# A change to a kernel

A Trainium2 kernel in raw Bass. Each change is traced through the code before it is run; then its result is given, and at the end why.

## The inputs

The reference program's inputs, by name, type and shape:

~~~text
x: float32 [8, 256, 256]
ctx_1024: float32 [8, 256, 256]
g_xattn: float32 [2]
g_ffn: float32 [2]
L0_ffn_gate_w: float32 [32, 256]
L0_ffn_gate_bias: float32 [32]
L0_ffn_w_gate: float32 [32, 128, 256]
L0_ffn_w_up: float32 [32, 128, 256]
L0_ffn_w_down: float32 [32, 256, 128]
L0_ffn_sh_gate: float32 [256, 256]
L0_ffn_sh_up: float32 [256, 256]
L0_ffn_sh_down: float32 [256, 256]
L1_xattn_Wq: float32 [256, 256]
L1_xattn_bq: float32 [256]
L1_xattn_Wk: float32 [256, 256]
L1_xattn_bk: float32 [256]
L1_xattn_Wv: float32 [256, 256]
L1_xattn_bv: float32 [256]
L1_xattn_Wo: float32 [256, 256]
L1_xattn_bo: float32 [256]
L1_ffn_gate_w: float32 [2, 256]
L1_ffn_w1: float32 [2, 256, 1024]
L1_ffn_b1: float32 [2, 1024]
L1_ffn_w2: float32 [2, 1024, 256]
L1_ffn_b2: float32 [2, 256]
L1_ffn_sw1: float32 [256, 1024]
L1_ffn_sb1: float32 [1024]
L1_ffn_sw2: float32 [1024, 256]
L1_ffn_sb2: float32 [256]
~~~

## The kernel

This version passes the check below. Parts that the changes do not touch are left out, as marked.

~~~python
from contextlib import ExitStack
import concourse.bass as bass
from concourse import mybir
F32 = mybir.dt.float32
F16 = mybir.dt.float16
BF16 = mybir.dt.bfloat16
I32 = mybir.dt.int32
ALU = mybir.AluOpType
ACT = mybir.ActivationFunctionType
AX = mybir.AxisListType
ds = bass.ds
P = 128
B, S, D = 8, 256, 256
TOK = B * S
NT = TOK // P
KC = D // P
CH = 512
NC = TOK // CH
CT = CH // P
E, INNER, GROUPS, TOP_GROUPS, TOP_K = 32, 128, 8, 4, 8
# ... lines 21 to 24 left out
HEADS, DH, WINDOW = 16, 16, 64
SPAN = P + WINDOW
# ... lines 27 to 34 left out
QD = 2 * D
W1_COLS = BLOCKS * 2 * D
ATT_COLS = KC * (QD + QD + D + D)
REST = W1_COLS + ATT_COLS
PIECES = 16
PW = REST // PIECES
WS = 64.0
# ... lines 42 to 63 left out
        self.engine, self.sem, self.at = engine, sem, 0
    def inc(self, ins):
        ins.then_inc(self.sem, 1)
        self.at = self.at + 1
# ... lines 68 to 70 left out
def since(engine, sem, count):
    if not isinstance(count, int) or count > 0:
        engine.wait_ge(sem, count)
def flat(t):
    return t[:, :, :].rearrange("p a n -> p (a n)")
def one(a):
    return a.rearrange("p a n -> p (a n)")
def two_layers(nc, x, ctx_in, ctxT_in, wexp, wrest, rows_in, cols_in, out):
    st = ExitStack()
    with st:
# ... lines 81 to 113 left out
        wr_hi, wr_lo = big[:, 0:REST], big[:, REST:2 * REST]
        uT_hi, uT_lo, sT_hi, sT_lo = (
# ... lines 116 to 119 left out
        stage = sb("stage", [P, 4, D])
# ... lines 121 to 123 left out
        pc_raw = sb("pc_raw", [P, PW])
# ... lines 125 to 127 left out
        H_lo = sb("H_lo", [P, 4, CH], F16)
# ... lines 129 to 136 left out
        headsel = sb("headsel", [P, HEADS, P], BF16)
# ... lines 138 to 146 left out
        nmT = sb("nmT", [P, 2 * P], BF16)
# ... lines 148 to 172 left out
        tile_no, before, ones16 = wide[:, 0:8 * TILES], wide[:, 8 * TILES:8 * TILES + P], \
# ... lines 174 to 208 left out
        aT = act_s[:, :, :].bitcast(F16).rearrange("p a (s k n) -> p a s k n", s=2, k=KC)
# ... lines 210 to 223 left out
        tq = sT_hi[:, 0, :].bitcast(F32)
        tk = sT_hi[:, 1, :].bitcast(F32)
        HEAD = 2 * SPAN + WINDOW
        P_hi = [one(sT_lo)[:, n * 2 * HEAD:(n + 1) * 2 * HEAD] for n in range(4)]
        P_lo = [flat(ew_raw).bitcast(F16)[:, n * 2 * HEAD:(n + 1) * 2 * HEAD] for n in range(3)] + [qa[:, 2, 0:2 * HEAD]]
        def spans(t):
            return t.rearrange("p (h n) -> p h n", h=2)
        def both_spans(t):
            first = spans(t)
            return bass.AP(tensor=first.tensor, offset=first.offset,
                           ap=[first.ap[0], first.ap[1], [SPAN + WINDOW, 2], [1, SPAN]])
        qh = qa[:, 1, :]
        qs = [flat(H_hi)[:, 0:1024], qa[:, 0, :]]
# ... lines 237 to 244 stand in the diff
        cT_hi, cT_lo = cT[:, 0, :, :], cT[:, 1, :, :]
        cx = decs
        ctx_raw = flat(TM)
        A_Q = W1_COLS
        A_K = A_Q + KC * QD
        A_V = A_K + KC * QD
        A_O = A_V + KC * D
        ps = st.enter_context(nc.psum_tensor("ps", [P, 8, 512], F32))
        ps16 = [ps[:, n, :].bitcast(F16) for n in range(8)]
        HTt = [act_s[:, n, 2 * P:4 * P].bitcast(F16) for n in range(2)]
# ... lines 255 to 296 left out
        q_done, k_done, v_done = sem("q_done"), sem("k_done"), sem("v_done")
        tq_done, tk_done, qh_done, kh_done = sem("tq_done"), sem("tk_done"), sem("qh_done"), sem("kh_done")
        v_out, v_hi_done = sem("v_out"), sem("v_hi_done")
        q_ready, k_ready, v_ready = sem("q_ready"), sem("k_ready"), sem("v_ready")
        rows_done, max_done = sem("rows_done"), sem("max_done")
        nm_turned, nm_hi_done, nm_ready = sem("nm_turned"), sem("nm_hi_done"), sem("nm_ready")
        sT_done, exp_done = sem("sT_done"), sem("exp_done")
        p_hi_done, p_split, av_done, av_read = sem("p_hi_done"), sem("p_split"), sem("av_done"), sem("av_read")
        cx_ready, cx_turned, c_hi_done, c_split = sem("cx_ready"), sem("cx_turned"), sem("c_hi_done"), sem("c_split")
        o_done, x_added = sem("o_done"), sem("x_added")
# ... lines 307 to 309 left out
        floor_done, floor_added = sem("floor_done"), sem("floor_added")
        r2_hi_done, r2_lo_done, x3_stored = sem("r2_hi_done"), sem("r2_lo_done"), sem("x3_stored")
        GATED, RANKED, LISTED = 1, 2, 3
# ... lines 313 to 319 stand in the diff
        EVICT_AT = {8: 6, 9: 7}
        EARLY_ROWS = {(B - 2, 1): 0, (B - 2, 4): 1, (B - 2, 6): 2, (B - 1, 0): 3, (B - 1, 1): 4, (B - 1, 4): 5}
# ... lines 322 to 327 left out
        def rows_home(n):
            return (rows_st, 0) if n in (0, 1, 2, 4) else (stage, 1 if n == 6 else 0)
        def at_step(table, b, n):
            return table.get((b, n)) if isinstance(b, int) else None
        HALF = NT // 2
        EARLY = 4
# ... lines 334 to 339 stand in the diff
            return n if n < 2 else 5 + (n - 2) % 3
        def later(i):
            return not isinstance(i, int) or i > 0
# ... lines 343 to 352 left out
        def within(b):
            return not isinstance(b, int) or b < B
# ... lines 355 to 413 left out
        def _(pool):
# ... lines 415 to 428 left out
            for qt in range(2):
                v = maskb[:, qt, :].rearrange("p (h q) -> p h q", h=2)
                step.inc(nc.gpsimd.affine_select(out=v, in_=v, pattern=[[0, 2], [-1, SPAN]],
                                                 base=WINDOW * (1 + qt), channel_multiplier=1,
                                                 compare_op=ALU.is_ge, fill=NEG))
                step.wait()
                step.inc(nc.gpsimd.affine_select(out=v, in_=v, pattern=[[0, 2], [1, SPAN]],
                                                 base=WINDOW * (1 - qt), channel_multiplier=-1,
# ... lines 437 to 463 left out
            def rows_lo(n):
                pool.wait_ge(rows_hi_done, n + 1)
                nc.gpsimd.tensor_tensor(H16[:, 2 * n:2 * n + 2, D:2 * D], R[:, 2 * n:2 * n + 2, :],
                                        H16[:, 2 * n:2 * n + 2, 0:D], ALU.subtract).then_inc(rows_lo_done, 1)
            def set_lo(m):
                hi, lo = set_home(m)
                pool.wait_ge(raw_hi_done, m + 1)
                nc.gpsimd.tensor_tensor(lo, raw[m % RAWS], hi, ALU.subtract).then_inc(raw_split[m % RAWS], 1)
# ... lines 472 to 522 left out
            def fetch(b, g):
                if b:
                    pool.wait_ge(z_added, 16 * (b - 1) + 4 * g + 4)
                t = 2 * b + g // 2
                for k in range(4 * (g % 2), 4 * (g % 2) + 4):
                    nc.gpsimd.indirect_dma_start(
                        out=Z[:, (g // 2) * TOP_K + k, :], out_offset=None, in_=y_rows,
                        in_offset=bass.IndirectOffsetOnAxis(ap=slot_of[:, t * TOP_K + k:t * TOP_K + k + 1], axis=0))\
                        .then_inc(z_moved[g], 16)
            for q in range(BODY):
# ... lines 533 to 541 stand in the diff
                                        V2[par][:, :, 0:DH], ALU.subtract).then_inc(v_ready, 1)
            def add_bias(b):
                pool.wait_ge(turns[1].rows_ready, b + 1)
                xb = X[:, 2 * b:2 * b + 2, :]
                nc.gpsimd.tensor_tensor(xb, xb, tgb[:, 0, :].unsqueeze(1).broadcast_to([P, 2, D]), ALU.add)\
                    .then_inc(bias_added, 1)
            def rows2_lo(n):
                pool.wait_ge(r2_hi_done, n + 1)
                t, at = rows_home(n)
                nc.gpsimd.tensor_tensor(H2[:, n, :, D:2 * D], t[:, 2 * at:2 * at + 2, :],
# ... lines 552 to 585 stand in the diff
                pool.wait_ge(ctx_split, 2)
# ... lines 587 to 589 left out
                step.inc(nc.gpsimd.iota(lane2, pattern=[[1, P]], base=0, channel_multiplier=0,
                                        allow_small_or_imprecise_dtypes=True))
                step.inc(nc.gpsimd.iota(tok2_i, pattern=[[1, NT]], base=0, channel_multiplier=NT))
                step.inc(nc.gpsimd.iota(step_i, pattern=[[1, STEPS2]], base=-1, channel_multiplier=0))
                step.inc(nc.gpsimd.iota(tile2_i, pattern=[[1, 2 * STEPS2]], base=-2, channel_multiplier=0))
                step.wait()
                step.inc(nc.gpsimd.affine_select(out=before2, in_=before2, pattern=[[1, P]], base=0,
# ... lines 597 to 604 left out
            def add_bias2(c):
                pool.wait_ge(turns[2].rows_ready, 2 * c + 2)
                pool.wait_ge(floor_added, 1)
# ... lines 608 to 662 left out
        def _(act):
# ... lines 664 to 670 left out
            nc.scalar.activation(gw_hi[:, :], cols[:, C_GW:C_GW + KC * E], ACT.Copy, scale=WS).then_inc(gw_split, 1)
# ... lines 672 to 706 left out
            def hidden_hi(u):
                act.wait_ge(prod_done, u + 1)
                since(act, down_done, 1 + u % 2 if u >= 4 else 0)
                nc.scalar.activation(H_hi[:, u % 4, :], prod[:, u % 2, :], ACT.Copy).then_inc(H_hi_done, 1)
# ... lines 711 to 728 left out
            nc.scalar.activation(lg, ps[:, 7, :], ACT.Tanh, scale=0.5 / WS).then_inc(gate_tanh_done, 1)
# ... lines 730 to 744 left out
            def tile_turned(s, q):
                act.wait_ge(g_turned, s + 1)
                since(act, gu_done, s - 1)
                nc.scalar.activation(gT[:, q % 2, :], ps16[q % 2], ACT.Copy).then_inc(gt_done, 1)
            def tile_silu(s, q):
                act.wait_ge(gu_done, s + 1)
                since(act, tprod_done, s - 1)
                nc.scalar.activation(act_s[:, q % 2, 0:2 * P].rearrange("p (j n) -> p j n", j=2),
                                     ps[:, 2 + q % 2, :].rearrange("p (j w n) -> p j w n", j=2, w=2)[:, :, 0, :],
                                     ACT.Silu, scale=1.0 / WS).then_inc(tsilu_done, 1)
# ... lines 755 to 777 left out
            for n in range(2):
                nc.scalar.activation(one(uT_hi)[:, n * TOK:n * TOK + TOK], ctx_raw[:, n * TOK:n * TOK + TOK], ACT.Copy)\
# ... lines 780 to 782 left out
            def query(b):
# ... lines 784 to 804 stand in the diff
                    .then_inc(c_hi_done, 1)
            def values_hi(b, par):
                act.wait_ge(v_out, b + 1)
                since(act, av_done, 8 * b - 8)
                nc.scalar.activation(V2[par][:, :, 0:DH], vt.rearrange("p (n d) -> p n d", d=DH), ACT.Copy)\
                    .then_inc(v_hi_done, 1)
            def query_rows(b):
                act.wait_ge(shift_ready, b + 3)
                since(act, turns[1].turned, b)
                for h in range(2):
                    c = ds(2 * b + h, 1)
                    last = nc.scalar.activation(rows_st[:, h, :], one(X[:, c, :]), ACT.Identity, bias=shift[:, c],
                                                scale=rstd[:, c])
                last.then_inc(turns[1].rows_ready, 1)
            def rows2_hi(n):
                act.wait_ge(turns[2].rows_ready, n + 1)
                t, at = rows_home(n)
                nc.scalar.activation(H2[:, n, :, 0:D], t[:, 2 * at:2 * at + 2, :], ACT.Copy)\
                    .then_inc(r2_hi_done, 1)
            def probabilities_hi(b, n):
                act.wait_ge(exp_done, 8 * b + n + 1)
                since(act, av_done, 8 * b + n - 3)
                nc.scalar.activation(both_spans(P_hi[n % 4]), PT[:, n % 4, :, :].rearrange("p h (t q) -> p h t q", t=2),
                                     ACT.Copy).then_inc(p_hi_done, 1)
            def attend(b, par):
                for n in range(8):
                    act.wait_ge(sT_done, 8 * b + n + 1)
                    since(act, p_split, 8 * b + n - 3)
# ... lines 833 to 840 stand in the diff
                        query_turn_hi(b + 2, par)
                    k = at_step(EARLY_EVICT, b, n)
                    if k is not None:
                        rows2_hi(k)
                        turn_hi(turns[2], k, EARLY_BANK[k])
# ... lines 846 to 859 stand in the diff
            query_rows(0)
# ... lines 861 to 865 left out
            query_turn_hi(1, 1)
# ... lines 867 to 880 stand in the diff
                since(act, h_split, n - 1)
                if n < FIRST:
                    u = n % UB
                    nc.scalar.activation(act_s[:, n % 2, :], ps[:, n % 2, :], ACT.Relu,
                                         bias=cols[:, C_B1 + u:C_B1 + u + 1], scale=1.0 / WS).then_inc(relu_done, 1)
                else:
                    k, u = (n - FIRST) // UB, n % UB
                    act.wait_ge(route_step, BIASES)
                    nc.scalar.activation(act_s[:, n % 2, 0:SU], ps[:, n % 2, 0:SU], ACT.Relu,
                                         bias=bias2[:, k, u:u + 1], scale=1.0 / WS).then_inc(relu_done, 1)
# ... lines 891 to 905 left out
        def _(dve):
# ... lines 907 to 945 left out
            def even_rows(n):
                c = 2 * n
                nc.vector.tensor_scalar(R[:, c, :], X[:, c, :], mean[:, c:c + 1], rstd[:, c:c + 1],
                                        ALU.subtract, ALU.mult).then_inc(turns[0].rows_ready, 1)
# ... lines 950 to 992 left out
            nc.vector.scalar_tensor_tensor(gw_lo[:, :], cols[:, C_GW:C_GW + KC * E], WS, gw_hi[:, :], ALU.mult,
                                           ALU.subtract).then_inc(gw_split, 1)
# ... lines 995 to 1005 left out
            def turn_lo(t, n, bank):
                dve.wait_ge(t.hi_done, n + 1)
                cut = ds(n * 2 * P, 2 * P)
                nc.vector.tensor_tensor(hT_lo[:, :, cut], ps[:, bank, :].rearrange("p (k n) -> p k n", k=KC),
                                        hT_hi[:, :, cut], ALU.subtract).then_inc(t.lo_done, 1)
            def set_lo(m):
                hi, lo = set_home(m)
# ... lines 1013 to 1020 left out
            def piece_lo(n):
                dve.wait_ge(pc_hi_done, n + 1)
                w = slice(PIECE_ORDER[n] * PW, PIECE_ORDER[n] * PW + PW)
                nc.vector.scalar_tensor_tensor(wr_lo[:, w], piece_room[n], WS, wr_hi[:, w],
                                               ALU.mult, ALU.subtract).then_inc(pc_split, 1)
# ... lines 1026 to 1197 left out
            def more_constants():
# ... lines 1199 to 1206 left out
                nc.vector.tensor_tensor(gd_lo[:, :], gd[:, :], gd_hi[:, :], ALU.subtract).then_inc(gd_ready, 1)
# ... lines 1208 to 1231 left out
            def tile_hidden_lo(s, q):
                dve.wait_ge(th_hi_done, s + 1)
                nc.vector.tensor_tensor(H_lo[:, q % BODY, 0:2 * P], prod[:, q % 2, 0:2 * P],
                                        H_hi[:, q % BODY, 0:2 * P], ALU.subtract).then_inc(th_lo_done, 1)
# ... lines 1236 to 1282 left out
            for t in P_hi + P_lo[3:]:
                last = nc.vector.memset(spans(t)[:, :, SPAN:SPAN + WINDOW], 0.0)
            dve.wait_ge(pc_split, 3)
            last = nc.vector.memset(one(nm_parts.rearrange("p t j r -> p t (j r)")), 0.0)
            step.inc(last)
            step.wait()
            def split_queries(b, par):
                dve.wait_ge(qh_done, b + 1)
                since(dve, sT_done, 8 * b - 8)
                nc.vector.scalar_tensor_tensor(qs[par], qh, slotm[:, 0:1], tq, ALU.mult, ALU.add).then_inc(q_ready, 1)
            def values_out(b):
# ... lines 1294 to 1300 stand in the diff
                dve.wait_ge(rows_done, 8 * b + n + 1)
                a = 2
                o = nm[:, qt, :].rearrange("p (j g) -> p j g", j=4)[:, 2 * jp:2 * jp + 2, 2 * gp:2 * gp + 2]
                nc.vector.tensor_reduce(o, ps[:, a:a + 2, 0:2 * SPAN].rearrange("p a (g q) -> p a g q", g=2),
                                        AX.X, ALU.max, negate=True).then_inc(max_done, 1)
            def context_lo(b):
                dve.wait_ge(c_hi_done, b + 1)
                nc.vector.tensor_tensor(cT_lo, ps[:, context_bank(b), :].rearrange("p (k n) -> p k n", k=KC), cT_hi,
                                        ALU.subtract).then_inc(c_split, 1)
            def add_attention(b):
# ... lines 1311 to 1313 left out
                nc.vector.scalar_tensor_tensor(xb, ps[:, output_bank(b), :], tgw[:, 1:2], xb, ALU.mult, ALU.add)\
                    .then_inc(x_added, 1)
            def batch_stats(b):
                dve.wait_ge(x_added, b + 1)
                tile_stats(2 * b)
                return tile_stats(2 * b + 1)
            def half_context(b, half):
                dve.wait_ge(av_done, 8 * b + 4 * half + 4)
# ... lines 1322 to 1326 left out
                dve.wait_ge(av_read, 2 * b + half + 1)
# ... lines 1328 to 1334 left out
            def probabilities_lo(b, n):
                dve.wait_ge(p_hi_done, 8 * b + n + 1)
                nc.vector.tensor_tensor(both_spans(P_lo[n % 4]), PT[:, n % 4, :, :].rearrange("p h (t q) -> p h t q", t=2),
                                        both_spans(P_hi[n % 4]), ALU.subtract).then_inc(p_split, 1)
            def part_maxima(b):
# ... lines 1340 to 1342 left out
                step.inc(nc.vector.tensor_copy(nm_parts[:, :, :, 0:GRP], of_part))
                step.wait()
                nc.vector.tensor_tensor(nm_parts[:, :, :, GRP:2 * GRP], of_part, nm_parts[:, :, :, 0:GRP],
# ... lines 1346 to 1352 stand in the diff
                for k in range(4 * (g % 2), 4 * (g % 2) + 4):
                    done = 16 * b + (g // 2) * TOP_K + k
                    since(dve, z_added, done)
                    xt = one(X[:, t, :])
# ... lines 1357 to 1369 left out
            def query_turn_lo(b, par):
                dve.wait_ge(turns[1].hi_done, b + 1)
                nc.vector.tensor_tensor(aT[:, par, 1, :, :], ps[:, 5, :].rearrange("p (k n) -> p k n", k=KC),
                                        aT[:, par, 0, :, :], ALU.subtract).then_inc(turns[1].lo_done, 1)
            def attend(b, par):
                for n in range(8):
                    if within(b + 1):
                        maxima(b + 1, n)
                    if n == 7 and within(b + 1):
# ... lines 1379 to 1382 left out
                        probabilities_lo(b, n - 2)
                    if n == 2 and later(b):
# ... lines 1385 to 1390 stand in the diff
                        add_attention(b - 1)
                    if n == 5 and within(b + 2):
                        query_shift(b + 2)
                    if n == 6 and within(b + 2):
                        query_turn_lo(b + 2, par)
                    if n == 0 and not within(b + 2):
                        if within(b + 1):
# ... lines 1398 to 1405 left out
                    if k is not None:
                        turn_lo(turns[2], k, EARLY_BANK[k])
                if within(b + 1):
                    turn_maxima(b + 1)
                probabilities_lo(b, 6)
# ... lines 1411 to 1428 stand in the diff
            query_moments(0)
            values_out(0)
# ... lines 1431 to 1452 left out
            dve.wait_ge(pc_split, PIECES)
            for t in P_lo[:3]:
# ... lines 1455 to 1469 stand in the diff
                dve.wait_ge(bias2_added, c + 1)
                for t in range(CT):
# ... lines 1472 to 1627 left out
        def _(pe):
            def three(o, a_hi, a_lo, b_hi, b_lo, start, stop, **kw):
                nc.tensor.matmul(o, a_hi, b_hi, start=start, stop=False, **kw)
                nc.tensor.matmul(o, a_hi, b_lo, start=False, stop=False, **kw)
                return nc.tensor.matmul(o, a_lo, b_hi, start=False, stop=stop, **kw)
# ... lines 1633 to 1729 left out
            def tile_turn(s, q):
                pe.wait_ge(g_loaded[q], 32 * ((s - q) // BODY) + 32 if isinstance(s, int) else 8 * (s - q) + 32)
# ... lines 1732 to 1791 left out
            with pe.Fori(2, BODIES) as i:
# ... lines 1793 to 1798 left out
            tile_down(TPAIRS - 1, BODY - 1, offsets(BODY - 1))
# ... lines 1800 to 1827 stand in the diff
                return t.rearrange("p (g n) -> p g n", g=4)
            def score_rows(b, par, n):
                qt, gp, jp = n // 4, (n // 2) % 2, n % 2
                if n == 0:
                    pe.wait_ge(q_ready, b + 1)
                    pe.wait_ge(kh_done, b + 1)
                else:
                    pe.wait_ge(max_done, 8 * b + n)
                for jj in range(2):
                    nc.tensor.matmul(ps[:, 2 + jj, 0:2 * SPAN], identb[:, :], maskb[:, qt, :], start=True,
                                     stop=False, skip_group_check=True)
                for gg in range(2):
                    for jj in range(2):
                        sl = slice(32 * (2 * jp + jj), 32 * (2 * jp + jj) + 32)
# ... lines 1842 to 1854 stand in the diff
                    nc.tensor.matmul(ps[:, jj, 0:2 * SPAN].rearrange("p (t q) -> p t q", t=2), identb[:, :],
                                     maskb[:, :, 0:SPAN], start=True, stop=False, skip_group_check=True)
                for kt in range(2):
# ... lines 1858 to 1865 stand in the diff
                                                    stop=(k == 2), skip_group_check=True)
                last.then_inc(sT_done, 1)
            def values(b, par, n):
                g, jp = n // 2, n % 2
                pe.wait_ge(p_split, 8 * b + n + 1)
                if n % 4 == 0:
                    since(pe, av_read, 2 * b + n // 4)
                for jj in range(2):
                    h = 4 * g + 2 * jp + jj
                    w = slice((h % 8) * 2 * HV, (h % 8 + 1) * 2 * HV)
                    for qt in range(2):
                        for kt in range(2):
                            at = jj * HEAD + kt * SPAN + qt * P
                            for k, p in enumerate((P_hi, P_lo)):
                                last = nc.tensor.matmul(ps[:, 6 + qt, w], p[n % 4][:, at:at + P],
                                                        V2[par][:, kt * HEADS + h, :], start=(kt + k == 0),
                                                        stop=(kt + k == 2), skip_group_check=True)
                last.then_inc(av_done, 1)
            def turn_context(b):
                pe.wait_ge(cx_ready, 2 * b + 2)
                if isinstance(b, int) and b == B - 1:
                    pe.wait_ge(turns[2].lo_done, 6)
                for k in range(KC):
                    for qt in range(2):
                        last = nc.tensor.transpose(ps[:, context_bank(b), k * 2 * P + qt * P:k * 2 * P + qt * P + P],
                                                   cx[:, qt, k * P:k * P + P], ident[:, 0:P])
                last.then_inc(cx_turned, 1)
# ... lines 1893 to 1902 stand in the diff
                    for k in range(KC):
                        w = slice(A_O + k * D, A_O + k * D + D)
                        c = slice(qt * P, qt * P + P)
                        last = three(ps[:, output_bank(b), qt * D:qt * D + D], cT_hi[:, k, c], cT_lo[:, k, c], wr_hi[:, w],
                                     wr_lo[:, w], k == 0, k == KC - 1)
                last.then_inc(o_done, 1)
            def floor_rows():
                pe.wait_ge(gd_ready, 2)
                pe.wait_ge(pc_split, PIECES)
                for n in range(2 * UB):
                    w = slice((UB + n) * 2 * D + D, (UB + n + 1) * 2 * D)
                    f_hi, f_lo = (f[:, n:n + 1].broadcast_to([P, P]) for f in (floor_hi, floor_lo))
                    last = three(ps[:, 4, 0:D], f_hi, f_lo, wr_hi[:, w], wr_lo[:, w], n == 0, n == 2 * UB - 1)
                last.then_inc(floor_done, 1)
            def gates(n):
                for t in (2 * n, 2 * n + 1):
                    c = slice(t * P, t * P + P)
                    for k in range(KC):
                        last = three(ps[:, 2, t:t + 1], hT_hi[:, k, c], hT_lo[:, k, c], gd_hi[:, k:k + 1],
# ... lines 1922 to 1974 left out
            def second(n, at):
                pe.wait_ge(h_split, n + 1)
                u = n % UB
                if n < FIRST:
                    c = n // UB
                    if n == 0:
                        pe.wait_ge(x_added, B - 1)
                        pe.wait_ge(c_split, B - 1)
# ... lines 1983 to 1987 left out
                    tiles, bank, w_hi, w_lo = CT, 4 + 2 * (c % 2), wr_hi[:, w], wr_lo[:, w]
                else:
# ... lines 1990 to 1992 left out
                    tiles, bank = 2, 4 + k % 2
# ... lines 1994 to 2000 left out
            def first_hidden():
                pe.wait_ge(exp_done, 8 * B)
                hidden(0, None)
                hidden(1, None)
            def turn_maxima(b):
                pe.wait_ge(nm_hi_done, b + 1)
                since(pe, c_split, b - 1)
                if within(b + 1):
                    pe.wait_ge(turns[1].lo_done, b + 2)
# ... lines 2010 to 2016 stand in the diff
                pe.wait_ge(nm_ready, b + 1)
                pe.wait_ge(q_ready, b + 1)
                pe.wait_ge(k_ready, b + 1)
                for n in range(8):
# ... lines 2021 to 2029 stand in the diff
                    if 3 <= n < 7:
# ... lines 2031 to 2036 stand in the diff
                        t, at = rows_home(k)
                        turn(turns[2], k, at, EARLY_BANK[k], t)
                    if n == 6 and within(b + 2):
# ... lines 2040 to 2064 stand in the diff
            pe.wait_ge(tq_done, 1)
            for n in range(8):
# ... lines 2067 to 2081 stand in the diff
                if n + 2 == FIRST:
                    at = expert2()
                if n + 2 < LAST:
                    hidden(n + 2, at)
                for k in TURN_AT:
                    if n == TURN_AT[k]:
                        pe.wait_ge(turns[2].lo_done, k)
                        pe.wait_ge(c_split, B)
                        t, at = rows_home(k)
                        turn(turns[2], k, at, 3, t)
                if n == LOW_GATES:
                    pe.wait_ge(gd_ready, 1)
                    pe.wait_ge(x_added, B)
# ... lines 2095 to 2122 left out
        cut = slice(s * P, s * P + P)
# ... lines 2124 to 2156 left out
~~~

## The check

Each version is built for the chip and then run in the instruction-level simulator with its race detector on. The run must end, and the outputs must be finite and agree with the reference within bounds. A version can fail by a data race, a semaphore race, a deadlock, NaN or inf, wrong values, a read of memory that it has not written, or a refusal by the build. The simulator fills memory that was never written with NaN and refuses most reads of bytes that still belong to an earlier tile.

## Change 1, to the kernel above

~~~diff
--- before.py
+++ after.py
@@ -237,8 +237,9 @@
         nm_parts = pc_raw[:, 0:P].bitcast(BF16).rearrange("p (t j r) -> p t j r", t=2, j=4)
         GRP = HEADS // 4
         nm_sel = headsel[:, 0:GRP, :]
-        kh = [flat(H_lo)[:, n * 1024:n * 1024 + 1024] for n in range(2)]
-        kl = [flat(stage).bitcast(F16)[:, n * 1024:n * 1024 + 1024] for n in range(2)]
+        kh = [flat(H_lo)[:, n * 1024:n * 1024 + 1024] for n in range(2)] + [pc_raw[:, P:P + 512].bitcast(F16)]
+        kl = [flat(stage).bitcast(F16)[:, n * 1024:n * 1024 + 1024] for n in range(2)] + \
+            [one(headsel[:, 4:12, :]).bitcast(F16)]
         V2 = [flat(t)[:, 0:2 * HEADS * 2 * HV].rearrange("p (n d) -> p n d", d=2 * HV) for t in (ew_hi, ew_lo)]
         vt = prod[:, 1, :]
         cT = prod[:, 0, :].bitcast(F16).rearrange("p (s k n) -> p s k n", s=2, k=KC)
@@ -313,7 +314,6 @@
         SECOND, OFFS, HOT = 1, 2, NT + 3
         BIASES, LIST_OUT = HOT + 1, HOT + 2
         G_BASE, IN_BASE, ROWS_BASE = 32 * BODIES, 64 * B, 64
-        LOOPED = (B - 4) // 2 * 2
         GATES_AFTER, FIRST_UNITS = (3, 5), (5, 7)
         ROWS_AT = {6: 6, 7: 7}
         TURN_AT = {6: 7, 7: 8}
@@ -334,6 +334,14 @@
         FFN_EARLY = 12
         def context_bank(b):
             return 5 if within(b + 1) else 3
+        def key_banks(b):
+            return (2, 3) if b < 2 else (4, 4)
+        def query_banks(b):
+            return (0, 1) if b < 2 else (4, 5)
+        def value_bank(b):
+            return 4 if b == 0 else 5
+        def maxima_bank(b):
+            return 5 if b == 0 else 2
         def output_bank(b):
             return 4 if within(b + 1) else 2
         def turn_bank(n):
@@ -533,9 +541,9 @@
                 pool.wait_ge(y_stored[q], 16 * BODIES)
             for g in range(4):
                 fetch(0, g)
-            def keys_lo(b, par):
+            def keys_lo(b):
                 pool.wait_ge(kh_done, b + 1)
-                nc.gpsimd.tensor_tensor(kl[par], tk, kh[par], ALU.subtract).then_inc(k_ready, 1)
+                nc.gpsimd.tensor_tensor(kl[b % 3], tk, kh[b % 3], ALU.subtract).then_inc(k_ready, 1)
             def values_lo(b, par):
                 pool.wait_ge(v_hi_done, b + 1)
                 nc.gpsimd.tensor_tensor(V2[par][:, :, HV:HV + DH], vt.rearrange("p (n d) -> p n d", d=DH),
@@ -552,34 +560,37 @@
                                         H2[:, n, :, 0:D], ALU.subtract).then_inc(r2_lo_done, 1)
             def attend(b, par):
                 if b + 3 < B:
-                    for g in range(4):
-                        fetch(b + 3, g)
+                    fetch(b + 3, 0)
+                    fetch(b + 3, 1)
+                add_bias(b)
+                if b + 3 < B:
+                    fetch(b + 3, 2)
                 if b + 2 < B:
                     inverse_root(7 + b, 2 * b + 4, 2 * b + 6)
+                    keys_lo(b + 2)
                 if b == B - 2:
                     inverse_root(5 + B, 0, FIRST_TILES)
                 if b == B - 1:
                     inverse_root(6 + B, FIRST_TILES, FFN_EARLY)
-                add_bias(b)
+                if b + 1 < B:
+                    values_lo(b + 1, 1 - par)
+                if b + 3 < B:
+                    fetch(b + 3, 3)
                 if b >= B - 2:
                     for n in range(3):
                         rows2_lo(3 * (b - B + 2) + n)
-                if b + 2 < B:
-                    keys_lo(b + 2, par)
-                    values_lo(b + 2, par)
             fetch(1, 0)
             inverse_root(5, 0, 2)
             for g in range(1, 4):
                 fetch(1, g)
-            keys_lo(0, 0)
+            keys_lo(0)
             values_lo(0, 0)
             fetch(2, 0)
             fetch(2, 1)
             inverse_root(6, 2, 4)
             fetch(2, 2)
             fetch(2, 3)
-            keys_lo(1, 1)
-            values_lo(1, 1)
+            keys_lo(1)
             for b in range(B):
                 attend(b, b % 2)
             def routing_constants():
@@ -784,21 +795,24 @@
                 act.wait_ge(q_done, b + 1)
                 since(act, q_ready, b)
                 for g in range(4):
-                    last = nc.scalar.activation(tq[:, g * D:g * D + D], ps[:, g // 2, (g % 2) * D:(g % 2) * D + D],
+                    last = nc.scalar.activation(tq[:, g * D:g * D + D],
+                                                ps[:, query_banks(b)[g // 2], (g % 2) * D:(g % 2) * D + D],
                                                 ACT.Identity, bias=bq4[:, g:g + 1], scale=0.25 / WS)
                 last.then_inc(tq_done, 1)
                 act.wait_ge(tq_done, b + 1)
                 nc.scalar.activation(qh, tq, ACT.Copy).then_inc(qh_done, 1)
-            def key(b, par):
-                act.wait_ge(k_done, b + 1)
+            def key(b, half):
+                act.wait_ge(k_done, 2 * b + half + 1)
                 since(act, k_ready, b)
-                for g in range(4):
+                for g in (2 * half, 2 * half + 1):
                     last = nc.scalar.activation(tk[:, g * D:g * D + D],
-                                                ps[:, 2 + g // 2, (g % 2) * D:(g % 2) * D + D],
+                                                ps[:, key_banks(b)[half], (g % 2) * D:(g % 2) * D + D],
                                                 ACT.Identity, bias=bkc[:, g:g + 1], scale=1.0 / WS)
                 last.then_inc(tk_done, 1)
-                act.wait_ge(tk_done, b + 1)
-                nc.scalar.activation(kh[par], tk, ACT.Copy).then_inc(kh_done, 1)
+                if half:
+                    act.wait_ge(tk_done, 2 * b + 2)
+                    since(act, sT_done, 8 * b - 16)
+                    nc.scalar.activation(kh[b % 3], tk, ACT.Copy).then_inc(kh_done, 1)
             def context_hi(b):
                 act.wait_ge(cx_turned, b + 1)
                 nc.scalar.activation(cT_hi, ps[:, context_bank(b), :].rearrange("p (k n) -> p k n", k=KC), ACT.Copy)\
@@ -833,8 +847,14 @@
                     nc.scalar.activation(PT[:, n % 4, :, :], ps[:, 0:2, 0:2 * SPAN], ACT.Exp).then_inc(exp_done, 1)
                     if n >= 1:
                         probabilities_hi(b, n - 1)
+                    if n == 1 and within(b + 2):
+                        key(b + 2, 0)
                     if n == 2 and later(b):
                         context_hi(b - 1)
+                    if n == 3 and within(b + 2):
+                        key(b + 2, 1)
+                    if n == 4 and within(b + 1):
+                        values_hi(b + 1, 1 - par)
                     if n == 5 and within(b + 2):
                         query_rows(b + 2)
                     if n == 6 and within(b + 2):
@@ -846,14 +866,13 @@
                 probabilities_hi(b, 7)
                 if within(b + 2):
                     query(b + 2)
-                    key(b + 2, par)
-                    values_hi(b + 2, par)
             def query_turn_hi(b, par):
                 act.wait_ge(turns[1].turned, b + 1)
                 nc.scalar.activation(aT[:, par, 0, :, :], ps[:, 5, :].rearrange("p (k n) -> p k n", k=KC), ACT.Copy)\
                     .then_inc(turns[1].hi_done, 1)
             act.wait_ge(bias_rows, 1)
             key(0, 0)
+            key(0, 1)
             for n in range(4, 8):
                 piece_hi(n)
             values_hi(0, 0)
@@ -867,14 +886,10 @@
             for n in range(12, PIECES):
                 piece_hi(n)
             query(1)
+            key(1, 0)
             key(1, 1)
-            values_hi(1, 1)
             act.wait_ge(pc_split, PIECES)
-            attend(0, 0)
-            with act.Fori(0, LOOPED // 2) as i:
-                attend(2 * i + 1, 1)
-                attend(2 * i + 2, 0)
-            for b in range(LOOPED + 1, B):
+            for b in range(B):
                 attend(b, b % 2)
             def relu(n):
                 act.wait_ge(h_done, n + 1)
@@ -1294,7 +1309,7 @@
                 dve.wait_ge(v_done, b + 1)
                 since(dve, v_ready, b)
                 nc.vector.scalar_tensor_tensor(
-                    vt.rearrange("p (k n) -> p k n", k=2), ps[:, 4, :].rearrange("p (k n) -> p k n", k=2), 1.0 / WS,
+                    vt.rearrange("p (k n) -> p k n", k=2), ps[:, value_bank(b), :].rearrange("p (k n) -> p k n", k=2), 1.0 / WS,
                     rows[:, R_BV:R_BV + D].unsqueeze(1).broadcast_to([P, 2, D]), ALU.mult, ALU.add).then_inc(v_out, 1)
             def maxima(b, n):
                 qt, gp, jp = n // 4, (n // 2) % 2, n % 2
@@ -1346,7 +1361,7 @@
                                         ALU.subtract).then_inc(nm_hi_done, 1)
             def turn_maxima(b):
                 dve.wait_ge(nm_turned, b + 1)
-                nc.vector.tensor_copy(nmT[:, :], ps[:, 5, 0:2 * P]).then_inc(nm_ready, 1)
+                nc.vector.tensor_copy(nmT[:, :], ps[:, maxima_bank(b), 0:2 * P]).then_inc(nm_ready, 1)
             def add_rows(b, g):
                 t = ds(2 * b + g // 2, 1)
                 dve.wait_ge(z_moved[g], 64 * b + 64)
@@ -1385,6 +1400,8 @@
                         context_lo(b - 1)
                     if n < 4 and within(b + 2):
                         add_rows(b + 2, n)
+                    if n == 3 and within(b + 1):
+                        values_out(b + 1)
                     if n == 4 and within(b + 2):
                         query_moments(b + 2)
                     if n == 6 and later(b):
@@ -1411,18 +1428,15 @@
                 if not later(b):
                     floor_row()
                 probabilities_lo(b, 7)
+                if later(b):
+                    batch_stats(b - 1)
                 if within(b + 2):
                     split_queries(b + 2, par)
-                if later(b):
-                    batch_stats(b - 1)
                 half_context(b, 1)
-                if within(b + 2):
-                    values_out(b + 2)
             def floor_row():
                 dve.wait_ge(floor_done, 1)
                 nc.vector.scalar_tensor_tensor(tgb[:, 1, :], ps[:, 4, 0:D], tgw[:, 3:4], tgb[:, 1, :],
                                                ALU.mult, ALU.add).then_inc(floor_added, 1)
-            STEPS = 9
             for g in range(4):
                 add_rows(0, g)
                 piece_lo(4 + g)
@@ -1455,15 +1469,7 @@
                 last = nc.vector.memset(spans(t)[:, :, SPAN:SPAN + WINDOW], 0.0)
             step.inc(last)
             step.wait()
-            values_out(1)
-            attend(0, 0)
-            base = step.at
-            with dve.Fori(0, LOOPED // 2) as i:
-                for par in (1, 0):
-                    step.at = base + 2 * STEPS * i + STEPS * (1 - par)
-                    attend(2 * i + 2 - par, par)
-            step.at = base + STEPS * LOOPED
-            for b in range(LOOPED + 1, B):
+            for b in range(B):
                 attend(b, b % 2)
             def add_shared2(c):
                 dve.wait_ge(d_done, UB * c + UB)
@@ -1800,28 +1806,38 @@
             pe.wait_ge(consts_ready, IDENTB)
             pe.wait_ge(ctx_split, 2)
             pe.wait_ge(pc_split, 4)
-            def project_wide(at, bank, hi, lo, done):
-                for g in range(4):
+            def project_half(at, half, bank, hi, lo):
+                for g in (2 * half, 2 * half + 1):
                     for k in range(KC):
                         w = slice(at + k * QD + g * P, at + k * QD + g * P + P)
-                        last = three(ps[:, bank + g // 2, (g % 2) * D:(g % 2) * D + D], wr_hi[:, w], wr_lo[:, w],
+                        last = three(ps[:, bank, (g % 2) * D:(g % 2) * D + D], wr_hi[:, w], wr_lo[:, w],
                                      hi(k), lo(k), k == 0, k == KC - 1)
-                    if g == 3:
-                        last.then_inc(done, 1)
+                return last
             def project_queries(b, par):
                 pe.wait_ge(turns[1].lo_done, b + 1)
-                project_wide(A_Q, 0, lambda k: aT[:, par, 0, k, :], lambda k: aT[:, par, 1, k, :], q_done)
-            def project_keys(b):
-                project_wide(A_K, 2, lambda k: uT_hi[:, k, ds(b * S, S)], lambda k: uT_lo[:, k, ds(b * S, S)], k_done)
+                if b >= 2:
+                    pe.wait_ge(x_added, b - 2)
+                    pe.wait_ge(floor_added, 1)
+                for half in range(2):
+                    last = project_half(A_Q, half, query_banks(b)[half], lambda k: aT[:, par, 0, k, :],
+                                        lambda k: aT[:, par, 1, k, :])
+                last.then_inc(q_done, 1)
+            def project_keys(b, half):
+                if b >= 2:
+                    pe.wait_ge(tq_done, b)
+                    pe.wait_ge(tk_done, 2 * b + half)
+                project_half(A_K, half, key_banks(b)[half], lambda k: uT_hi[:, k, ds(b * S, S)],
+                             lambda k: uT_lo[:, k, ds(b * S, S)]).then_inc(k_done, 1)
             def project_values(b):
-                since(pe, v_ready, b)
-                since(pe, x_added, b - 2)
-                since(pe, floor_added, b - 1 if isinstance(b, int) and b < 3 else 0)
+                if b:
+                    pe.wait_ge(c_split, b - 1)
+                    pe.wait_ge(tq_done, b + 1)
+                    pe.wait_ge(nm_ready, b)
                 for kt in range(2):
                     for k in range(KC):
                         w = slice(A_V + k * D, A_V + k * D + D)
                         c = ds(b * S + kt * P, P)
-                        last = three(ps[:, 4, kt * D:kt * D + D], uT_hi[:, k, c], uT_lo[:, k, c], wr_hi[:, w],
+                        last = three(ps[:, value_bank(b), kt * D:kt * D + D], uT_hi[:, k, c], uT_lo[:, k, c], wr_hi[:, w],
                                      wr_lo[:, w], k == 0, k == KC - 1)
                 last.then_inc(v_done, 1)
             def by_group(t):
@@ -1842,13 +1858,13 @@
                         last = nc.tensor.matmul(
                             ps[:, 2 + jj, gg * SPAN:gg * SPAN + SPAN],
                             by_group(qs[par])[sl, 2 * gp + gg, qt * P:qt * P + P],
-                            by_group(kh[par])[sl, 2 * gp + gg, qt * WINDOW:qt * WINDOW + SPAN],
+                            by_group(kh[b % 3])[sl, 2 * gp + gg, qt * WINDOW:qt * WINDOW + SPAN],
                             start=False, stop=(gg == 1), skip_group_check=True)
                 last.then_inc(rows_done, 1)
             def score_columns(b, par, n):
                 g, jp = n // 2, n % 2
-                if n == 0 and within(b + 1):
-                    pe.wait_ge(tq_done, b + 2)
+                if n == 0 and b == 0:
+                    pe.wait_ge(tq_done, 2)
                 else:
                     pe.wait_ge(exp_done, 8 * b + n)
                 for jj in range(2):
@@ -1858,8 +1874,8 @@
                     at = slice(kt * WINDOW, kt * WINDOW + SPAN)
                     keys = slice(kt * P, kt * P + P)
                     q = by_group(qs[par])[:, g, at]
-                    for k, (a, m) in enumerate(((nm_sel[:, g, :], nmT[:, at]), (by_group(kh[par])[:, g, keys], q),
-                                                (by_group(kl[par])[:, g, keys], q))):
+                    for k, (a, m) in enumerate(((nm_sel[:, g, :], nmT[:, at]), (by_group(kh[b % 3])[:, g, keys], q),
+                                                (by_group(kl[b % 3])[:, g, keys], q))):
                         for jj in range(2):
                             sl = slice(32 * (2 * jp + jj), 32 * (2 * jp + jj) + 32)
                             last = nc.tensor.matmul(ps[:, jj, kt * SPAN:kt * SPAN + SPAN], a[sl], m[sl], start=False,
@@ -1893,10 +1909,9 @@
             def project_out(b):
                 pe.wait_ge(c_split, b + 1)
                 if within(b + 2):
-                    pe.wait_ge(v_ready, b + 3)
-                elif within(b + 1):
-                    pe.wait_ge(v_ready, B)
-                    pe.wait_ge(x_added, b)
+                    pe.wait_ge(tk_done, 2 * min(b + 4, B))
+                if b == 0:
+                    pe.wait_ge(floor_added, 1)
                 if isinstance(b, int) and b == B - 1:
                     pe.wait_ge(turns[2].lo_done, 6)
                 for qt in range(2):
@@ -2010,7 +2025,7 @@
                 if isinstance(b, int) and b == B - 1:
                     pe.wait_ge(turns[2].lo_done, 3)
                 for qt in range(2):
-                    last = nc.tensor.matmul(ps[:, 5, qt * P:qt * P + P], nm_parts[:, qt, :, :].rearrange("p j r -> p (j r)"),
+                    last = nc.tensor.matmul(ps[:, maxima_bank(b), qt * P:qt * P + P], nm_parts[:, qt, :, :].rearrange("p j r -> p (j r)"),
                                             identb[:, :], start=True, stop=True, skip_group_check=True)
                 last.then_inc(nm_turned, 1)
             def attend(b, par):
@@ -2021,9 +2036,15 @@
                     score_columns(b, par, n)
                     if within(b + 1):
                         score_rows(b + 1, 1 - par, n)
+                    if n == 0 and within(b + 2):
+                        project_keys(b + 2, 0)
                     if n == 1 and later(b):
                         turn_context(b - 1)
-                    if n == 3 and later(b):
+                    if n == 2 and within(b + 2):
+                        project_keys(b + 2, 1)
+                    if n == 3 and within(b + 1):
+                        project_values(b + 1)
+                    if n == 4 and later(b):
                         project_out(b - 1)
                     if n == 3:
                         pe.wait_ge(v_ready, b + 1)
@@ -2031,6 +2052,7 @@
                         values(b, par, n - 3)
                     k = at_step(EARLY_TURN, b, n)
                     if k is not None:
+                        pe.wait_ge(v_out, B)
                         since(pe, turns[2].lo_done, k - 1 if k in (4, 5) else k)
                         if k == 0:
                             pe.wait_ge(c_split, B - 2)
@@ -2040,25 +2062,22 @@
                         query_turn(b + 2)
                     if n == 5 and not later(b):
                         floor_rows()
+                values(b, par, 4)
+                if within(b + 2):
+                    project_queries(b + 2, par)
                 if within(b + 1):
                     turn_maxima(b + 1)
-                values(b, par, 4)
-                if within(b + 2):
-                    pe.wait_ge(exp_done, 8 * b + 8)
-                    project_queries(b + 2, par)
                 values(b, par, 5)
                 if not within(b + 1):
                     first_hidden()
-                if within(b + 2):
-                    project_keys(b + 2)
                 values(b, par, 6)
-                if within(b + 2):
-                    project_values(b + 2)
                 values(b, par, 7)
             def query_turn(b):
-                since(pe, c_split, b - 2)
+                if b >= 2:
+                    pe.wait_ge(v_out, b)
                 turn(turns[1], b, 0, 5, rows_st)
-            project_keys(0)
+            project_keys(0, 0)
+            project_keys(0, 1)
             project_values(0)
             query_turn(0)
             project_queries(0, 0)
@@ -2067,15 +2086,11 @@
                 score_rows(0, 0, n)
                 if n == 5:
                     query_turn(1)
-                    project_values(1)
             project_queries(1, 1)
             turn_maxima(0)
-            project_keys(1)
-            attend(0, 0)
-            with pe.Fori(0, LOOPED // 2) as i:
-                attend(2 * i + 1, 1)
-                attend(2 * i + 2, 0)
-            for b in range(LOOPED + 1, B):
+            project_keys(1, 0)
+            project_keys(1, 1)
+            for b in range(B):
                 attend(b, b % 2)
             at = None
             for n in range(LAST):
~~~

### Trace

1. The hunks in order:
- SBUF names: third slots `kh[2]` (`pc_raw[:, P:P + 512]`) and `kl[2]` (`headsel[:, 4:12, :]`).
- `LOOPED` removed.
- New `key_banks`, `query_banks`, `value_bank`, `maxima_bank` (PSUM banks 0 to 5).
- Pool: `keys_lo` indexes `b % 3`; attend reordered, `values_lo(b + 1)` one batch ahead, `values_lo(1, 1)` gone from the prologue.
- ACT: `query` reads `query_banks`; `key` split in halves on `k_done`/`tk_done`; keys at n=1 and n=3, values at n=4; Fori unrolled.
- DVE: `values_out` reads `value_bank`, moves to n=3; `turn_maxima` reads `maxima_bank`; `batch_stats` before `split_queries`; Fori and `STEPS` gone.
- PE: `project_half`, new waits in `project_queries`, `project_keys`, `project_values`, `project_out`; score reads `kh[b % 3]`, `kl[b % 3]`; in attend, `project_queries` now stands before `turn_maxima`; `query_turn` waits `v_out`; prologue and loop changed.

2. Third slots. `pc_raw[:, P:P + 512]` is 512 fp32, viewed as 1024 fp16. `headsel[:, 4:12, :]` is 8·128 = 1024 two-byte elements. `nm_parts` takes `pc_raw` columns 0..127 and `nm_sel` takes headsel 0..3, so there is no overlap with either. `kh[2]` is first written by `key(2, 1)` in ACT `attend(0)`, after `act.wait_ge(pc_split, PIECES)`, so the pieces are finished with. PW depends on BLOCKS, which is left out.

3. Is a slot rewritten while still read? `key(3, 1)` writes `kh[0]` after `since(act, sT_done, 8 * b - 16)` = 8, which is all of `score_columns(0)`. `keys_lo(3)` follows through `kh_done` 4. For b = 6 and 7 the slots are 0 and 1, the same stage halves as before, so `rows_home` meets the same owners. Closed.

4. Bank 4 in a middle trip, b = 3. `project_keys(5, 0)` waits `tq_done` 5 (the last ACT read by `query(4)`) and `tk_done` 10. `project_keys(5, 1)` reuses bank 4 after `tk_done` 11, so half 0 has been read. `project_out(2)` at n=4 waits `tk_done` 2·min(6, 8) = 12, which is `key(5, 1)`. `project_queries(5)` waits `x_added` 3, which is `add_attention(2)`. Ordered.

5. Bank 5 in the same trip. `turn_context(2)` at n=1, then `project_values(4)` after `c_split` 3, then `query_turn(5)` after `v_out` 5, which is `values_out(4)`, then `project_queries(5)` after `turns[1].lo_done` 6. Ordered. `turn_maxima(4)` in bank 2 waits `nm_hi_done` 5, after all maxima; the next attend waits `nm_ready` before bank 2 is written again.

6. Does `floor_rows` at b=0, n=5 write bank 4 under ACT's `key(2, 1)` read? It has no `tk_done` wait of its own. `score_columns(0, 0, 5)` just before it waits `exp_done` 5, meaning the exp of n=4. ACT issues that exp after key's `act.wait_ge(tk_done, 2 * b + 2)` = 6. The read is over; closed.

7. `floor_added` at the first attend. PE for b=0 after its n loop runs:
`values(b, par, 4)`, then `project_queries(b + 2, par)`, then `turn_maxima(b + 1)`.
`project_queries(2, 0)` has `b >= 2` true and issues `pe.wait_ge(x_added, 0)`, which passes, and `pe.wait_ge(floor_added, 1)`. Which instruction gives that 1? The one printed increment is `floor_row` on DVE: `.then_inc(floor_added, 1)`. It needs `floor_done` 1, which PE `floor_rows` gives at n=5. So PE has done its part already.

8. Where is DVE when it must run `floor_row`? DVE `attend(0)` ends its n loop with:
`if within(b + 1): turn_maxima(b + 1)`
`probabilities_lo(b, 6)`
`if not later(b): floor_row()`
So `turn_maxima(1)` comes first. It issues `dve.wait_ge(nm_turned, b + 1)` = 2.

9. Who raises `nm_turned` to 2? Only PE `turn_maxima` ends with `last.then_inc(nm_turned, 1)`. The prologue's `turn_maxima(0)` gives 1. The second is `turn_maxima(1)` in `attend(0)`, which now stands behind `project_queries(2, 0)` on PE. A wait on an engine holds everything behind it in that stream.

10. The cycle, with values: PE holds at `floor_added` >= 1 (value 0). DVE holds at `nm_turned` >= 2 (value 1). PE's increment to 2 is behind PE's wait; DVE's `floor_row` is behind DVE's wait. Could another engine break it? ACT and Pool print no increment of either semaphore. Could the left-out DVE lines inside the loop call `floor_row` early? The printed call after the loop is guarded only by `not later(b)` and is a single call for b=0; an extra early call is not shown. The old order avoided the cycle: PE ran `turn_maxima(b + 1)` before the `floor_added` wait in `project_values(2)`.

11. Would anything fail before this point? Prologue: `project_keys(0, *)` in banks 2 and 3, values in bank 4, queries in 0 and 1. `turn_maxima(0)` in bank 5 waits `turns[1].lo_done` 2. `project_keys(1, *)` follows `nm_hi_done` 1, so banks 2 and 3 have been read. `project_keys(2, 0)` needs `tk_done` 4, raised by `key(1, 1)`, which ACT issues after `values_hi(0, 0)` waited `v_out` 1; bank 4 is free.
`score_rows(1, 1, 0)` waits `kh_done` 2, so `key(1)` has left banks 2 and 3. `project_values(1)` at n=3 waits `c_split` 0, `tq_done` 2 and `nm_ready` 1, so bank 5 is free of maxima.

12. Pool in `attend(0)`: `keys_lo(2)` waits `kh_done` 3 from ACT n=3; ACT's `key(2, 0)` waits `k_ready` 2, raised by `keys_lo(1)` before attend. `values_lo(1, 1)` waits `v_hi_done` 2 from ACT n=4, which needs `values_out(1)` at DVE n=3 and PE n=3. No stop there. ACT reaches `query(2)` and waits `q_done` 3, behind the same PE wait.

13. For b >= 1 the new PE order alone is harmless: `x_added` b comes from `add_attention(b - 1)` at DVE n=6, before DVE's `turn_maxima`. Only b=0 closes the cycle, through `floor_row`.

14. Weighing: the printed waits give a cycle between PE and DVE at the end of the first attend on every schedule, and no earlier race was found in the traced accesses. The left-out lines are the only doubt. The forecast is a hang: PE in `project_queries(2, 0)` on `floor_added`, DVE in `turn_maxima(1)` on `nm_turned`.

Verdict before the run: it deadlocks (chance of passing: 3 in 100).

### Result

The version deadlocked.

~~~text
DeadlockException: Deadlock detected!
simulate(): machine quiescent with 44 timeline(s) still parked — deadlock:
  core 0 I-1241: parked on SemWait { wait: SyncWait { sync_type: semaphore, id: 198, ant_name: Some("z_added"), wait_mode: sem_ge_imm, wait_value: Some(52), wait_reg: None }, receive_overhead_ns: 8 }
  core 0 I-2283: parked on SemWait { wait: SyncWait { sync_type: semaphore, id: 211, ant_name: Some("q_done"), wait_mode: sem_ge_imm, wait_value: Some(3), wait_reg: None }, receive_overhead_ns: 4 }
  core 0 I-250: parked on SemWait { wait: SyncWait { sync_type: semaphore, id: 251, ant_name: Some("r2_lo_done"), wait_mode: sem_ge_imm, wait_value: Some(1), wait_reg: None }, receive_overhead_ns: 0 }
  core 0 I-4179: parked on SemWait { wait: SyncWait { sync_type: semaphore, id: 225, ant_name: Some("nm_turned"), wait_mode: sem_ge_imm, wait_value: Some(2), wait_reg: None }, receive_overhead_ns: 7 }
  core 0 I-8416: parked on SemWait { wait: SyncWait { sync_type: semaphore, id: 249, ant_name: Some("floor_added"), wait_mode: sem_ge_imm, wait_value: Some(1), wait_reg: None }, receive_overhead_ns: 29 }
[cut]
~~~

## Trying a fix

Step 10 names this fault: I-8416 is PE in `project_queries(2, 0)`, parked on `floor_added` 1, and I-4179 is DVE in `turn_maxima(1)`, parked on `nm_turned` 2. `q_done` 3 is ACT behind PE. PE must issue `turn_maxima` before that wait.

~~~diff
--- before.py
+++ after.py
@@ -2064,8 +2064,8 @@
                         floor_rows()
                 values(b, par, 4)
+                if within(b + 1):
+                    turn_maxima(b + 1)
                 if within(b + 2):
                     project_queries(b + 2, par)
-                if within(b + 1):
-                    turn_maxima(b + 1)
                 values(b, par, 5)
                 if not within(b + 1):
~~~

PE raises `nm_turned` to 2 before it waits for `floor_added`, so DVE passes `turn_maxima(1)` and reaches `floor_row`. The maxima use bank 2 and wait for `nm_hi_done`; queries use banks 4 and 5, so the swap shares no bank. No count or space changes. The hang hid later batches: left-out turn steps waiting on `v_out` 8, or other users of the new key slots, could still fail. Passing is likelier. Chance of passing: 81 in 100.

The patched version passed the check.

The run confirms that PE's swap ends the deadlock and that the later batches, the third key slots included, pass the check (not run on a chip). The patch cures the fault. It takes back one reordering of the change: the query projections again stand behind the `nm_hi_done` wait in every attend that has both, though only b = 0 closed the cycle. Calling `floor_row()` before DVE's `turn_maxima(1)` is another place to mend.

## Why change 1 failed

The deciding rule comes from the code: a wait holds all later instructions of its engine. If the increment that another engine needs stands behind such a wait, and the increment that would satisfy the wait stands behind that other engine's own wait, neither can move. In the passing kernel PE ran `turn_maxima(b + 1)` before the `floor_added` wait in `project_values(2)`, and that order protected DVE's `floor_row()`. A chip would hang too (not run), since these semaphore waits can never be met; the Trainium skill's page on debugging hangs names unsatisfiable waits as a cause.

The trace in hindsight. The forecast was right, and by the real cause; steps 7 to 10 decided it. Recounted: `z_added` 52 is 16·3 + 4, the wait of `fetch(4, 0)`, so Pool had finished its first attend, as step 12 implies; `q_done` 3 is where that step left ACT. The result settles the doubt in steps 10 and 14 about an early `floor_row` call in left-out DVE lines: none had raised `floor_added`. Step 6 closed the bank 4 overlap through `exp_done` 5, and the patched version passed with no further wait there. Steps 4 and 5 rest on printed waits; the deadlocked run did not reach their batches, but the patched version ran them and passed.

To carry over. When work that carries a wait is moved ahead of another block on one engine, list the increments in that block and check whether the engine that must satisfy the moved wait needs one of them first, with the first trip traced separately for its one-time calls.
